# A change to a kernel

A Trainium2 kernel in raw Bass. Each change is traced through the code before it is run; then its result is given, and at the end why.

## The inputs

From the reference program:

~~~python
kernel_name = 'mk_cond_resid_d2_seqx_r4_7a098a'
~~~

The reference program's inputs, by name, type and shape:

~~~text
x: float32 [8, 256, 256]
cond_8: float32 [8, 8]
L0_cond_W_base: float32 [256, 256]
L0_cond_b_base: float32 [256]
L0_cond_As: float32 [8, 16, 256]
L0_cond_Bs: float32 [8, 256, 16]
L1_cond_skill_gate: float32 [8, 256, 1024]
L1_cond_skill_up: float32 [8, 256, 1024]
L1_cond_skill_down: float32 [8, 1024, 256]
L1_cond_shared_gate: float32 [256, 1024]
L1_cond_shared_up: float32 [256, 1024]
L1_cond_shared_down: float32 [1024, 256]
~~~

## The kernel

This version passes the check below. Lines that stand in the diff are not repeated here, as marked.

~~~python
from contextlib import ExitStack
import concourse.bass as bass
from concourse import mybir
def cond_resid_kernel(nc, x, small, base_wT, experts, shared, outT, B, E):
    F32, F32R, BF16, U32 = mybir.dt.float32, mybir.dt.float32r, mybir.dt.bfloat16, mybir.dt.uint32
    ALU, ACT, AX = mybir.AluOpType, mybir.ActivationFunctionType, mybir.AxisListType
    P = 128
    H, T = x.shape[0] // B, x.shape[1]
    KH = H // P
    ITEMS = 2
    PT = ITEMS * T
    IC = KH * T
    PAIRS = B // ITEMS
    CHUNKS = shared.shape[0] // P
    CW = shared.shape[1]
    QUARTERS = experts.shape[0] // (E * P)
    QC = CHUNKS // QUARTERS
    QW = QC * CW
    ROUTED = ITEMS * 2 * QUARTERS
    PER_S = ROUTED // CHUNKS
    STEPS = CHUNKS + ROUTED
# ... lines 22 to 30 stand in the diff
    RAW = 4
# ... lines 32 to 46 stand in the diff
        def sb(name, shape, dt=F32):
            return ctx.enter_context(nc.sbuf_tensor(name, shape, dt))
        def sem(name):
            return ctx.enter_context(nc.semaphore(name))
# ... lines 51 to 70 stand in the diff
        top_e = sb("top_e", [P, B, TOP], U32)
        share, share_mix, route_w = (sb(n, [P, B, 2]) for n in ("share", "share_mix", "route_w"))
        idle = sb("idle", [P, T], BF16)
        s_raw = sb("s_raw", [P, CW])
        s_hi, s_lo = sb("s_hi", [P, CHUNKS, CW], F32R), sb("s_lo", [P, CHUNKS, CW], F32R)
        w_raw = sb("w_raw", [P, RAW, QW])
        w_hi, w_lo = sb("w_hi", [P, SPLIT, QW], F32R), sb("w_lo", [P, SPLIT, QW], F32R)
        gelu = sb("gelu", [P, 2, PT])
        hid = sb("hid", [P, 2, PT])
        sb("hid_offset", [P, 48])
        hid_hi, hid_lo = sb("hid_hi", [P, HB, PT], F32R), sb("hid_lo", [P, HB, PT], F32R)
        y = sb("y", [P, KH, PT])
        def bank(name):
            return ctx.enter_context(nc.psum_tensor(name, [P, PT], F32))
        gate_ps = [bank(f"gate_ps{i}") for i in range(2)]
        up_ps = [bank(f"up_ps{i}") for i in range(2)]
# ... lines 87 to 95 stand in the diff
        routing = sem("routing")
        shifted_exp = sem("shifted_exp")
        top_done = sem("top_done")
        chosen = sem("chosen")
# ... lines 100 to 111 stand in the diff
        hid_done, hid_hi_done, hid_lo_done = sem("hid_done"), sem("hid_hi_done"), sem("hid_lo_done")
        down_done = sem("down_done")
        out_ready = sem("out_ready")
        y_done = sem("y_done")
        y_stored = [sem(f"y_stored{m}") for m in range(KH)]
        last_y_done, last_y_stored = sem("last_y_done"), sem("last_y_stored")
        x_v = x.rearrange("(b k p) t -> p (b k) t", p=P, k=KH)
        outT_v = outT.rearrange("(k p) t -> p k t", p=P)
        def out_of(it, i, m):
# ... lines 121 to 126 stand in the diff
            return tile[:, cols(parity(it) * (ITEMS * IC) + i * IC, IC)]
        def x1_chunk(tile, it, i, k):
            return tile[:, cols(parity(it) * (ITEMS * IC) + i * IC + k * T, T)]
        def x1_pair(tile, it, k):
            v = tile[:].rearrange("p (n t) -> p n t", t=T)
            start = parity(it) * (ITEMS * KH) + k
            if isinstance(start, int):
                return v[:, start:start + (ITEMS - 1) * KH + 1:KH, :]
            return v[:, bass.DynSlice(start, ITEMS, KH), :]
        def cols(start, n):
            return slice(start, start + n) if isinstance(start, int) else bass.ds(start, n)
        block = ctx.enter_context(nc.Block())
        @block.sync
# ... lines 140 to 153 stand in the diff
                    sp.dma_start(outT_v[:, m, cols(it * PT, PT)], y[:, m, :]).then_inc(y_stored[m], 16)
            def load_pair(it, first=False, last=False):
                for r in range(ROUTED):
                    if r == RAW + AHEAD and not first:
                        store_y(it - 1)
                    if r == RAW and not last:
# ... lines 160 to 181 stand in the diff
            load_pair(PAIRS - 1, last=True)
            last = (PAIRS - 1) * PT
            sp.wait_ge(last_y_done, KH)
            sp.dma_start(outT_v[:, :, last:last + T], y[:, :, 0:T]).then_inc(last_y_stored, 16)
            for m in range(KH):
                sp.wait_ge(last_y_done, KH + m + 1)
                sp.dma_start(outT_v[:, m, last + T:last + PT], y[:, m, T:PT]).then_inc(last_y_stored, 16)
            for m in range(KH):
                sp.wait_ge(y_stored[m], 16 * (PAIRS - 1))
            sp.wait_ge(last_y_stored, 16 * (1 + KH))
        @block.gpsimd
# ... lines 193 to 206 stand in the diff
                if earlier(it):
                    act.wait_ge(lora_ready, it * ITEMS)
# ... lines 209 to 217 stand in the diff
                act.wait_ge(w0_done, it * ITEMS + (i + 1))
                if earlier(it):
                    act.wait_ge(l0_ready, it * ITEMS)
                nc.scalar.activation(w0_hi[:, i, :], w0[:, i, :], ACT.Copy).then_inc(w0_hi_done, 1)
# ... lines 222 to 249 stand in the diff
                    if not first or s >= HB:
                        act.wait_ge(down_done, it * STEPS + (s - HB + 1))
                    nc.scalar.activation(hid_hi[:, s % HB, :], hid[:, s % 2, :], ACT.Copy).then_inc(hid_hi_done, 1)
                    if not last:
                        for i in range(ITEMS):
                            if s == X_STEP + i:
                                mixed_b_part(it + 1, i)
                                x_part(it + 1, i)
                            if s == W_STEP + i:
                                w0_part(it + 1, i)
                            if s == X1_STEP + i:
# ... lines 261 to 283 stand in the diff
            pair(PAIRS - 1, last=True)
        @block.vector
        def _(dve):
            route_n = [0]
            def link(ins):
                route_n[0] += 1
                ins.then_inc(routing, 1)
                dve.wait_ge(routing, route_n[0])
            def over_e(t):
                return t[:].broadcast_to([P, B, E])
            def route_shift():
                link(nc.vector.tensor_reduce(top_logit[:], logits, AX.X, ALU.max))
                link(nc.vector.tensor_tensor(shifted[:], logits, over_e(top_logit), ALU.subtract))
            def softmax():
                dve.wait_ge(shifted_exp, 1)
                link(nc.vector.tensor_reduce(total[:], shifted[:], AX.X, ALU.add))
                link(nc.vector.reciprocal(total[:], total[:]))
                link(nc.vector.tensor_tensor(prob[:], shifted[:], over_e(total), ALU.mult))
            def choose(items):
                for b in items:
                    nc.vector.max(top[:, b, :], prob[:, b, :]).then_inc(top_done, 1)
                for b in items:
                    dve.wait_ge(top_done, b + 1)
                    nc.vector.max_index(top_e[:, b, :], top[:, b, :], prob[:, b, :]).then_inc(chosen, 1)
            def weigh():
                link(nc.vector.tensor_tensor(both[:], top[:, :, 0:1], top[:, :, 1:2], ALU.add))
                link(nc.vector.reciprocal(both[:], both[:]))
                link(nc.vector.tensor_tensor(share[:], top[:, :, 0:2], both[:].broadcast_to([P, B, 2]), ALU.mult))
                link(nc.vector.tensor_scalar(share_mix[:], share[:], 1.0 - MIX, None, ALU.mult))
                link(nc.vector.scalar_tensor_tensor(route_w[:], share[:], MIX, share_mix[:], ALU.mult, ALU.add))
            weight_of = route_w[:].rearrange("p b n -> p (b n)")
            def lo_part(out, value, hi):
                return nc.vector.tensor_tensor(out, value, hi.bitcast(F32), ALU.subtract)
            def x_part(it, i):
# ... lines 318 to 333 stand in the diff
            def w0_part(it, i):
                dve.wait_ge(w0_hi_done, it * ITEMS + (i + 1))
                lo_part(w0_lo[:, i, :], w0[:, i, :], w0_hi[:, i, :]).then_inc(w0_lo_done, 1)
            def x1_make(it, i):
                dve.wait_ge(l0_ready, it * ITEMS + (i + 1))
                for m in range(KH):
# ... lines 340 to 352 stand in the diff
            def last_residual(i, m):
                it = PAIRS - 1
                if i < ITEMS - 1:
                    dve.wait_ge(down_done, it * STEPS + LAST_OF_FIRST_ITEM + 1)
                elif m < KH - 1:
                    dve.wait_ge(out_ready, it * (KH - 1) + (m + 1))
                else:
                    dve.wait_ge(down_done, it * STEPS + STEPS)
                if i == 0:
                    dve.wait_ge(y_stored[m], 16 * it)
                nc.vector.tensor_tensor(y[:, m, i * T:(i + 1) * T], out_of(it, i, m), x1_chunk(x1, it, i, m), ALU.add) \
                  .then_inc(last_y_done, 1)
            def residual(it, m):
                if m < KH - 1:
                    dve.wait_ge(out_ready, it * (KH - 1) + (m + 1))
                else:
                    dve.wait_ge(down_done, it * STEPS + STEPS)
                if earlier(it):
                    dve.wait_ge(y_stored[m], 16 * it)
                nc.vector.tensor_tensor(y[:, m, :].rearrange("p (i t) -> p i t", t=T),
# ... lines 373 to 381 stand in the diff
                        ins = nc.vector.tensor_tensor(hid[:, s % 2, :], gelu[:, s % 2, :], up_ps[s % 2][:], ALU.mult)
                    else:
                        w = weight_of[:, cols(it * 4 + n // QUARTERS, 1)]
                        ins = nc.vector.scalar_tensor_tensor(hid[:, s % 2, :], gelu[:, s % 2, :], w, up_ps[s % 2][:],
                                                             ALU.mult, ALU.mult)
                    ins.then_inc(hid_done, 1)
# ... lines 388 to 396 stand in the diff
                        quarter_part(it + 1, n + AHEAD - ROUTED)
                    dve.wait_ge(hid_hi_done, it * STEPS + (s + 1))
                    lo_part(hid_lo[:, s % HB, :], hid[:, s % 2, :], hid_hi[:, s % HB, :]).then_inc(hid_lo_done, 1)
# ... lines 400 to 406 stand in the diff
                                w0_make(it + 1, i)
                                w0_part(it + 1, i)
# ... lines 409 to 440 stand in the diff
            pair(PAIRS - 1, last=True)
            for i in range(ITEMS):
                for m in range(KH):
                    last_residual(i, m)
        @block.tensor
        def _(pe):
            def product(out, w, x, start, stop, items_share_bank=False):
                (wh, wl), (xh, xl) = w, x
                nc.tensor.matmul(out, wl, xh, start=start, stop=False, skip_group_check=items_share_bank)
                nc.tensor.matmul(out, wh, xl, start=False, stop=False, skip_group_check=items_share_bank)
                return nc.tensor.matmul(out, wh, xh, start=False, stop=stop, skip_group_check=items_share_bank)
            def lora(it):
                if earlier(it):
                    pe.wait_ge(x1_done, it * ITEMS)
                for i in range(ITEMS):
                    pe.wait_ge(mixed_b_hi_done, it * ITEMS + (i + 1))
                    pe.wait_ge(mixed_b_lo_done, it * ITEMS + (i + 1))
                    b = slice(i * H, (i + 1) * H)
                    for k in range(KH):
                        a = slice(k * P, (k + 1) * P)
                        ins = product(l0_ps[i][:, k * H:(k + 1) * H], (a_hi[:, a], a_lo[:, a]),
                                      (mixed_b_hi[:, b], mixed_b_lo[:, b]), True, True)
                    ins.then_inc(lora_ready, 1)
# ... lines 464 to 470 stand in the diff
                        for k in range(KH):
                            w = slice(k * H + m * P, k * H + (m + 1) * P)
                            c = slice(i * IC + k * T, i * IC + (k + 1) * T)
                            ins = product(l0_ps[i][:, m * T:(m + 1) * T], (w0_hi[:, i, w], w0_lo[:, i, w]),
# ... lines 475 to 481 stand in the diff
                         lambda k, i=i: (x1_chunk(x1_hi, it, i, k), x1_chunk(x1_lo, it, i, k))) for i in range(ITEMS)]
                i = n // (2 * QUARTERS)
                return w_hi[:, n % SPLIT, :], w_lo[:, n % SPLIT, :], [
# ... lines 485 to 512 stand in the diff
                    for ps, which, ready in ((gate_ps, GATE, gate_ready), (up_ps, UP, up_ready)):
                        for k in range(KH):
                            w = slice(which + k * P, which + (k + 1) * P)
                            ins = product(ps[0][:, i * T:(i + 1) * T], (s_hi[:, 0, w], s_lo[:, 0, w]),
                                          (x1_chunk(x1_hi, 0, i, k), x1_chunk(x1_lo, 0, i, k)), k == 0, k == KH - 1)
# ... lines 518 to 524 stand in the diff
                    hi, lo = s_hi[:, n, :], s_lo[:, n, :]
                    products = [(0, i * T, i) for i in range(ITEMS)]
                else:
                    i = n // (2 * QUARTERS)
                    hi, lo = w_hi[:, n % SPLIT, :], w_lo[:, n % SPLIT, :]
                    products = [(c * CW, c * T, i) for c in range(QC)]
                for m in range(KH):
                    if s == 0 and earlier(it):
                        pe.wait_ge(y_done, it * KH + (m + 1 - KH))
                    for n, (chunk, from_col, i) in enumerate(products):
                        w = slice(chunk + DOWN + m * P, chunk + DOWN + (m + 1) * P)
                        h = slice(from_col, from_col + T)
                        ins = product(out_of(it, i, m), (hi[:, w], lo[:, w]),
                                      (hid_hi[:, s % HB, h], hid_lo[:, s % HB, h]),
                                      s == 0 and (n == 0 or it == PAIRS - 1), False,
                                      items_share_bank=True)
                    if m == KH - 1:
                        ins.then_inc(down_done, 1)
                    elif s == STEPS - 1:
                        ins.then_inc(out_ready, 1)
            def pair(it, first=False, last=False):
                for s in range(STEPS):
                    if first and s == 0:
                        first_gate_up()
                    else:
                        gate_up(it, s, first)
                    if s >= LAG:
                        down(it, s - LAG)
                    elif not first:
                        down(it - 1, s - LAG + STEPS)
                    if not last:
                        if s == LORA_STEP:
                            lora(it + 1)
                        if s == L0_STEP:
                            layer0(it + 1)
            def keep_busy(n):
                for _ in range(n):
                    nc.tensor.matmul(out_ps[0][:, 0:T], idle[:, 0:P], idle[:], start=True, stop=True)
            pe.wait_ge(idle_set, 1)
            keep_busy(WARM)
            pe.wait_ge(a_hi_done, 1)
            pe.wait_ge(a_lo_done, 1)
# ... lines 567 to 572 stand in the diff
            pair(PAIRS - 1, last=True)
            for s in range(STEPS - LAG, STEPS):
                down(PAIRS - 1, s)
def kernel(**inputs):
    import numpy as np
    import concourse.bacc as bacc
    from concourse.bass_utils import run_bass_kernel_spmd
    P = 128
    a = {k: np.asarray(v) for k, v in inputs.items()}
    B, T, H = a["x"].shape
    E, R, C = a["L0_cond_As"].shape
    I = a["L1_cond_shared_gate"].shape[1]
    K, CH, QUARTERS = H // P, I // P, 4
    def chunks(gate, up, down):
        n = gate.shape[0]
        g, u = (w.reshape(n, K, P, CH, P).transpose(0, 3, 2, 1, 4).reshape(n, CH, P, K * P) for w in (gate, up))
        return np.concatenate([g, u, down.reshape(n, CH, P, H)], axis=3)
    w = chunks(a["L1_cond_skill_gate"], a["L1_cond_skill_up"], a["L1_cond_skill_down"])
    QC = CH // QUARTERS
    w = w.reshape(E, QUARTERS, QC, P, 3 * H).transpose(0, 1, 3, 2, 4).reshape(E * QUARTERS * P, QC * 3 * H)
    s = chunks(*(a[f"L1_cond_shared_{n}"][None] for n in ("gate", "up", "down"))).reshape(CH * P, 3 * H)
# ... lines 594 to 603 stand in the diff
        "experts": w,
        "shared": s,
    }
    arrays = {k: np.ascontiguousarray(v) for k, v in arrays.items()}
    nc = bacc.Bacc("TRN2", target_bir_lowering=False, num_devices=1)
    args = [nc.dram_tensor(k, v.shape, mybir.dt.from_np(v.dtype), kind="ExternalInput").ap()
            for k, v in arrays.items()]
    out = nc.dram_tensor("outT", (H, B * T), mybir.dt.float32, kind="ExternalOutput").ap()
    cond_resid_kernel(nc, *args, out, B, E)
    r = run_bass_kernel_spmd(nc, [arrays], core_ids=[0])
    return np.ascontiguousarray(r.results[0]["outT"].T).reshape(B, T, H)
~~~

## The check

Each version is built for the chip and then run in the instruction-level simulator with its race detector on. The run must end, and the outputs must be finite and agree with the reference within bounds. A version can fail by a data race, a semaphore race, a deadlock, NaN or inf, wrong values, a read of memory that it has not written, or a refusal by the build. The simulator fills memory that was never written with NaN and refuses most reads of bytes that still belong to an earlier tile. The race detector takes semaphore waits and drains, with what follows from them, as order. Queue order serves between TensorE's matmuls and transposes, except in the row-tile case below; on another engine it does not order a compute instruction's write after an earlier compute instruction's read, whatever the distance. It also counts as data races, when nothing orders them, two engines on one PSUM bank and 32-partition quadrant, reads included; two matmuls from different row tiles of one tiling mode into one bank and quadrant; and two Pool instructions in which different Q7 cores both read or both write the same 16 partitions, the cores being counted from each operand's start partition. A wait on an engine's compute instruction covers its earlier compute instructions. Most reads of SBUF or PSUM bytes last written under another tensor's name are refused, padding included.

## Change 1, to the kernel above

~~~diff
--- before.py
+++ after.py
@@ -22,9 +22,9 @@
     LORA_SCALE = 32.0 / 16.0
     MIX = 1.0 / 12.0
     GATE, UP, DOWN = 0, H, 2 * H
-    BIAS_AT, MIX_AT, LOGITS_AT = 0, KH, KH + B
-    A_AT = LOGITS_AT + B * E
-    B_AT = A_AT + H
+    MIX_AT, A_AT, BIAS_AT = 0, B, B + H
+    LOGITS_AT = BIAS_AT + KH
+    B_AT = LOGITS_AT + B * E
     assert small.shape == (P, B_AT + H) and PT == 512 and QC * T == PT and CW == 3 * H
     LAG = 2
     HB = 3
@@ -32,15 +32,21 @@
     SPLIT = 4
     AHEAD = 2
     TOP = 8
-    WARM, WARM_BETWEEN = 18, 28
+    WARM, WARM_BETWEEN, WARM_LAYER0 = 16, 10, 16
     X_STEP, LORA_STEP, W_STEP, L0_STEP, X1_STEP = 3, 6, 8, 11, 13
-    def step_of(r):
-        return (PER_S + 1) * (r // PER_S) + 1 + r % PER_S
+    def kinds_of(it):
+        return FIRST_KINDS if isinstance(it, int) and it == 0 else KINDS
+    def step_of(it, r):
+        return kinds_of(it).index((False, r))
     def earlier(it):
         return not isinstance(it, int) or it >= 1
     KINDS = []
     for j in range(CHUNKS):
         KINDS += [(True, j)] + [(False, j * PER_S + i) for i in range(PER_S)]
+    FIRST_KINDS = [(True, 0), (True, 1)]
+    for j in range(CHUNKS):
+        FIRST_KINDS += [(False, j * PER_S + i) for i in range(PER_S)] + [(True, j + 2)] * (j + 2 < CHUNKS)
+    assert len(KINDS) == len(FIRST_KINDS) == STEPS
     LAST_OF_FIRST_ITEM = max(s for s, (is_shared, n) in enumerate(KINDS) if is_shared or n < 2 * QUARTERS)
     ctx = ExitStack()
     with ctx:
@@ -51,20 +57,19 @@
         x_in = sb("x_in", [P, ITEMS * IC])
         x_hi, x_lo = sb("x_hi", [P, ITEMS * IC], F32R), sb("x_lo", [P, ITEMS * IC], F32R)
         small_in = sb("small_in", [P, B_AT + H])
-        bias, mix = small_in[:, BIAS_AT:MIX_AT], sb("mix", [P, B])
-        a_raw, b_raw = small_in[:, A_AT:B_AT], small_in[:, B_AT:B_AT + H]
+        bias, mix = small_in[:, BIAS_AT:LOGITS_AT], sb("mix", [P, B])
+        a_raw, b_raw = small_in[:, A_AT:BIAS_AT], small_in[:, B_AT:B_AT + H]
         sb("a_offset", [P, 16])
         a_hi, a_lo = sb("a_hi", [P, H], F32R), sb("a_lo", [P, H], F32R)
         sb("mixed_b_offset", [P, 48])
         mixed_b_hi, mixed_b_lo = sb("mixed_b_hi", [P, 2 * H], F32R), sb("mixed_b_lo", [P, 2 * H], F32R)
         base = sb("base", [P, KH * H])
         w0 = sb("w0", [P, 2, KH * H])
-        mixed_b = w0[:, 0, :]
         w0_hi, w0_lo = sb("w0_hi", [P, 2, KH * H], F32R), sb("w0_lo", [P, 2, KH * H], F32R)
         x1 = sb("x1", [P, 2 * ITEMS * IC])
         x1_hi, x1_lo = sb("x1_hi", [P, 2 * ITEMS * IC], F32R), sb("x1_lo", [P, 2 * ITEMS * IC], F32R)
         table = sb("table", [P, 4])
-        logits = small_in[:, LOGITS_AT:A_AT].rearrange("p (b e) -> p b e", e=E)
+        logits = small_in[:, LOGITS_AT:B_AT].rearrange("p (b e) -> p b e", e=E)
         shifted, prob = sb("shifted", [P, B, E]), sb("prob", [P, B, E])
         top_logit, total, both = (sb(n, [P, B, 1]) for n in ("top_logit", "total", "both"))
         top = sb("top", [P, B, TOP])
@@ -87,9 +92,12 @@
         out_ps = [bank(f"out_ps{m}") for m in range(KH)]
         l0_ps = [bank(f"l0_ps{i}") for i in range(ITEMS)]
         small_loaded = sem("small_loaded")
+        a_loaded = sem("a_loaded")
         base_loaded = sem("base_loaded")
+        first_x_loaded = [sem(f"first_x_loaded{i}") for i in range(ITEMS)]
         x_loaded = sem("x_loaded")
-        s_loaded = sem("s_loaded")
+        s_loaded, second_s_loaded = sem("s_loaded"), sem("second_s_loaded")
+        first_half_w_loaded = sem("first_half_w_loaded")
         w_loaded = [sem(f"w_loaded{i}") for i in range(RAW)]
         idle_set = sem("idle_set")
         table_set = sem("table_set")
@@ -100,12 +108,15 @@
         mix_scaled = sem("mix_scaled")
         a_hi_done, a_lo_done = sem("a_hi_done"), sem("a_lo_done")
         x_hi_done, x_lo_done = sem("x_hi_done"), sem("x_lo_done")
-        mixed_b_done = sem("mixed_b_done")
+        first_x_lo_done = sem("first_x_lo_done")
         mixed_b_hi_done, mixed_b_lo_done = sem("mixed_b_hi_done"), sem("mixed_b_lo_done")
         lora_ready = sem("lora_ready")
         w0_done, w0_hi_done, w0_lo_done = sem("w0_done"), sem("w0_hi_done"), sem("w0_lo_done")
         l0_ready = sem("l0_ready")
+        first_half_x1_done = sem("first_half_x1_done")
         x1_done, x1_hi_done, x1_lo_done = sem("x1_done"), sem("x1_hi_done"), sem("x1_lo_done")
+        first_s_lo_done = sem("first_s_lo_done")
+        first_half_w_hi_done, first_half_w_lo_done = sem("first_half_w_hi_done"), sem("first_half_w_lo_done")
         s_hi_done, s_lo_done = sem("s_hi_done"), sem("s_lo_done")
         w_hi_done, w_lo_done = sem("w_hi_done"), sem("w_lo_done")
         gate_ready, up_ready, gelu_done = sem("gate_ready"), sem("up_ready"), sem("gelu_done")
@@ -121,6 +132,8 @@
             if isinstance(it, int) and it == PAIRS - 1 and i == ITEMS - 1:
                 return l0_ps[m][:, 0:T]
             return out_ps[m][:, i * T:(i + 1) * T]
+        def s_raw_of(j):
+            return w_raw[:, RAW - 1, 0:CW] if j == 1 else s_raw[:]
         def parity(it):
             return it % 2 if isinstance(it, int) else it & 1
         def x1_item(tile, it, i):
@@ -140,14 +153,19 @@
         def _(sp):
             numbers = top_e[:].rearrange("p b n -> p (b n)")
             def load_x(it):
-                if earlier(it):
-                    sp.wait_ge(x1_done, it * ITEMS)
+                sp.wait_ge(x1_done, it * ITEMS)
                 sp.dma_start(x_in[:].rearrange("p (n t) -> p n t", t=T),
                              x_v[:, cols(it * (ITEMS * KH), ITEMS * KH), :]).then_inc(x_loaded, 16)
+            def load_first_x(i):
+                sp.dma_start(x_in[:, i * IC:(i + 1) * IC].rearrange("p (k t) -> p k t", t=T),
+                             x_v[:, i * KH:(i + 1) * KH, :]).then_inc(first_x_loaded[i], 16)
             def load_shared(j):
-                if j >= 1:
-                    sp.wait_ge(s_lo_done, j)
-                sp.dma_start(s_raw[:], shared[j * P:(j + 1) * P, :]).then_inc(s_loaded, 16)
+                if j == 2:
+                    sp.wait_ge(first_s_lo_done, 1)
+                elif j >= 3:
+                    sp.wait_ge(s_lo_done, j - 1)
+                sp.dma_start(s_raw_of(j), shared[j * P:(j + 1) * P, :]) \
+                  .then_inc(second_s_loaded if j == 1 else s_loaded, 16)
             def store_y(it):
                 for m in range(KH):
                     sp.wait_ge(y_done, it * KH + (m + 1))
@@ -160,22 +178,34 @@
                         load_x(it + 1)
                     item, choice = r // (2 * QUARTERS), r // QUARTERS % 2
                     if r % QUARTERS == 0:
-                        if first:
-                            sp.wait_ge(chosen, ITEMS if r == 0 else B)
+                        if first and r == 0:
+                            sp.wait_ge(chosen, 1)
+                        elif first and item > 0:
+                            sp.wait_ge(chosen, B)
                         e = sp.value_load(numbers[0:1, cols(it * (ITEMS * TOP) + item * TOP + choice, 1)],
                                           min_val=0, max_val=E - 1)
                         row = sp.snap(e * (QUARTERS * P))
                     if not first or r >= RAW:
                         sp.wait_ge(w_lo_done, it * ROUTED + (r - RAW + 1))
-                    sp.dma_start(w_raw[:, r % RAW, :], experts[bass.ds(row + (r % QUARTERS) * P, P), :]) \
-                      .then_inc(w_loaded[r % RAW], 16)
-                    if first and r % PER_S == PER_S - 1 and 1 + r // PER_S < CHUNKS:
-                        load_shared(1 + r // PER_S)
-            sp.dma_start(small_in[:], small).then_inc(small_loaded, 16)
-            load_x(0)
+                    elif r == RAW - 1:
+                        sp.wait_ge(s_lo_done, 1)
+                    if first and r == 0:
+                        sp.dma_start(w_raw[:, 0, 0:CW], experts[bass.ds(row, P), 0:CW]) \
+                          .then_inc(first_half_w_loaded, 16)
+                        sp.dma_start(w_raw[:, 0, CW:QW], experts[bass.ds(row, P), CW:QW]).then_inc(w_loaded[0], 16)
+                    else:
+                        sp.dma_start(w_raw[:, r % RAW, :], experts[bass.ds(row + (r % QUARTERS) * P, P), :]) \
+                          .then_inc(w_loaded[r % RAW], 16)
+                    if first and r % PER_S == PER_S - 1 and 2 + r // PER_S < CHUNKS:
+                        load_shared(2 + r // PER_S)
+            sp.dma_start(small_in[:, 0:BIAS_AT], small[:, 0:BIAS_AT]).then_inc(a_loaded, 16)
+            sp.dma_start(small_in[:, BIAS_AT:], small[:, BIAS_AT:]).then_inc(small_loaded, 16)
             sp.dma_start(base[:].rearrange("p (k n) -> p k n", k=KH), base_wT.rearrange("(k p) n -> p k n", p=P)) \
               .then_inc(base_loaded, 16)
+            for i in range(ITEMS):
+                load_first_x(i)
             load_shared(0)
+            load_shared(1)
             load_pair(0, first=True)
             with sp.Fori(1, PAIRS - 1) as it:
                 load_pair(it)
@@ -193,14 +223,13 @@
         def _(pool):
             nc.gpsimd.memset(table[:], 0.0).then_inc(table_set, 1)
             nc.gpsimd.memset(idle[:], 0.0).then_inc(idle_set, 1)
-            for i in range(ITEMS):
-                pool.wait_ge(x_hi_done, i + 1)
-                c = slice(i * IC, (i + 1) * IC)
-                nc.gpsimd.tensor_tensor(x_lo[:, c], x_in[:, c], x_hi[:, c].bitcast(F32), ALU.subtract) \
-                  .then_inc(x_lo_done, 1)
+            pool.wait_ge(x_hi_done, 1)
+            nc.gpsimd.tensor_tensor(x_lo[:, 0:IC], x_in[:, 0:IC], x_hi[:, 0:IC].bitcast(F32), ALU.subtract) \
+              .then_inc(first_x_lo_done, 1)
             pool.wait_ge(s_hi_done, 1)
+            pool.wait_ge(routing, 5)
             nc.gpsimd.tensor_tensor(s_lo[:, 0, :], s_raw[:], s_hi[:, 0, :].bitcast(F32), ALU.subtract) \
-              .then_inc(s_lo_done, 1)
+              .then_inc(first_s_lo_done, 1)
         @block.scalar
         def _(act):
             def mixed_b_part(it, i):
@@ -209,9 +238,11 @@
                 nc.scalar.activation(mixed_b_hi[:, i * H:(i + 1) * H], b_raw, ACT.Copy,
                                      scale=mix[:, cols(it * ITEMS + i, 1)]).then_inc(mixed_b_hi_done, 1)
             def x_part(it, i):
-                act.wait_ge(x_loaded, 16 * (it + 1))
                 if earlier(it):
+                    act.wait_ge(x_loaded, 16 * it)
                     act.wait_ge(l0_ready, it * ITEMS)
+                else:
+                    act.wait_ge(first_x_loaded[i], 16)
                 nc.scalar.activation(x_hi[:, i * IC:(i + 1) * IC], x_in[:, i * IC:(i + 1) * IC], ACT.Copy) \
                   .then_inc(x_hi_done, 1)
             def w0_part(it, i):
@@ -222,28 +253,48 @@
             def x1_part(it, i):
                 act.wait_ge(x1_done, it * ITEMS + (i + 1))
                 nc.scalar.activation(x1_item(x1_hi, it, i), x1_item(x1, it, i), ACT.Copy).then_inc(x1_hi_done, 1)
+            def first_x1_part(i):
+                for k in range(KH):
+                    act.wait_ge(x1_done if k == KH - 1 else first_half_x1_done, i + 1)
+                    ins = nc.scalar.activation(x1_chunk(x1_hi, 0, i, k), x1_chunk(x1, 0, i, k), ACT.Copy)
+                ins.then_inc(x1_hi_done, 1)
             def shared_part(j):
-                act.wait_ge(s_loaded, 16 * (j + 1))
-                nc.scalar.activation(s_hi[:, j, :], s_raw[:], ACT.Copy).then_inc(s_hi_done, 1)
+                if j == 1:
+                    act.wait_ge(second_s_loaded, 16)
+                else:
+                    act.wait_ge(s_loaded, 16 * max(j, 1))
+                nc.scalar.activation(s_hi[:, j, :], s_raw_of(j), ACT.Copy).then_inc(s_hi_done, 1)
+            def first_quarter_part():
+                act.wait_ge(first_half_w_loaded, 16)
+                nc.scalar.activation(w_hi[:, 0, 0:CW], w_raw[:, 0, 0:CW], ACT.Copy).then_inc(first_half_w_hi_done, 1)
+                act.wait_ge(w_loaded[0], 16)
+                nc.scalar.activation(w_hi[:, 0, CW:QW], w_raw[:, 0, CW:QW], ACT.Copy).then_inc(w_hi_done, 1)
             def quarter_part(it, r, known_free=False):
                 act.wait_ge(w_loaded[r % RAW], it * (16 * ROUTED // RAW) + 16 * (r // RAW + 1))
                 if r >= SPLIT:
-                    act.wait_ge(down_done, it * STEPS + (step_of(r - SPLIT) + 1))
+                    act.wait_ge(down_done, it * STEPS + (step_of(it, r - SPLIT) + 1))
                 elif not known_free:
-                    act.wait_ge(down_done, it * STEPS + (step_of(r - SPLIT + ROUTED) + 1 - STEPS))
+                    act.wait_ge(down_done, it * STEPS + (step_of(it - 1, r - SPLIT + ROUTED) + 1 - STEPS))
                 nc.scalar.activation(w_hi[:, r % SPLIT, :], w_raw[:, r % RAW, :], ACT.Copy).then_inc(w_hi_done, 1)
             def pair(it, first=False, last=False):
-                for s, (is_shared, n) in enumerate(KINDS):
+                for s, (is_shared, n) in enumerate(kinds_of(it)):
                     act.wait_ge(gate_ready, it * STEPS + (s + 1))
                     if not first or s >= 2:
                         act.wait_ge(hid_done, it * STEPS + (s - 1))
                     nc.scalar.activation(gelu[:, s % 2, :], gate_ps[s % 2][:], ACT.Gelu_apprx_tanh) \
                       .then_inc(gelu_done, 1)
-                    if is_shared:
-                        if first and n + 1 < CHUNKS:
-                            shared_part(n + 1)
+                    if first and s == 0:
+                        first_quarter_part()
+                    elif first and s + AHEAD < STEPS:
+                        next_shared, next_n = FIRST_KINDS[s + AHEAD]
+                        if next_shared:
+                            shared_part(next_n)
+                        else:
+                            quarter_part(it, next_n, known_free=True)
+                    elif is_shared:
+                        pass
                     elif n + AHEAD < ROUTED:
-                        quarter_part(it, n + AHEAD, known_free=first)
+                        quarter_part(it, n + AHEAD)
                     elif not last:
                         quarter_part(it + 1, n + AHEAD - ROUTED)
                     act.wait_ge(hid_done, it * STEPS + (s + 1))
@@ -261,23 +312,23 @@
                                 x1_part(it + 1, i)
             act.wait_ge(table_set, 1)
             nc.scalar.activation(table[:, 0:1], table[:, 1:2], ACT.Exp)
-            act.wait_ge(small_loaded, 16)
+            act.wait_ge(a_loaded, 16)
             nc.scalar.activation(a_hi[:], a_raw, ACT.Copy).then_inc(a_hi_done, 1)
             act.wait_ge(mix_scaled, 1)
+            act.wait_ge(small_loaded, 16)
             for i in range(ITEMS):
                 mixed_b_part(0, i)
             x_part(0, 0)
             act.wait_ge(routing, 2)
             nc.scalar.activation(shifted[:], shifted[:], ACT.Exp).then_inc(shifted_exp, 1)
+            for i in range(ITEMS):
+                w0_part(0, i)
             x_part(0, 1)
-            for i in range(ITEMS):
-                w0_part(0, i)
             shared_part(0)
             nc.scalar.activation(table[:, 2:3], table[:, 3:4], ACT.Gelu_apprx_tanh)
-            x1_part(0, 0)
-            quarter_part(0, 0, known_free=True)
-            x1_part(0, 1)
-            quarter_part(0, 1, known_free=True)
+            for i in range(ITEMS):
+                first_x1_part(i)
+            shared_part(1)
             pair(0, first=True)
             with act.Fori(1, PAIRS - 1) as it:
                 pair(it)
@@ -318,16 +369,12 @@
                 dve.wait_ge(x_hi_done, it * ITEMS + (i + 1))
                 c = slice(i * IC, (i + 1) * IC)
                 lo_part(x_lo[:, c], x_in[:, c], x_hi[:, c]).then_inc(x_lo_done, 1)
-            def mixed_b_make(it, i):
-                if earlier(it):
-                    dve.wait_ge(w0_hi_done, it * ITEMS)
-                nc.vector.tensor_scalar(mixed_b[:, i * H:(i + 1) * H], b_raw, mix[:, cols(it * ITEMS + i, 1)], None,
-                                        ALU.mult).then_inc(mixed_b_done, 1)
             def mixed_b_part(it, i):
-                dve.wait_ge(mixed_b_done, it * ITEMS + (i + 1))
                 dve.wait_ge(mixed_b_hi_done, it * ITEMS + (i + 1))
                 c = slice(i * H, (i + 1) * H)
-                lo_part(mixed_b_lo[:, c], mixed_b[:, c], mixed_b_hi[:, c]).then_inc(mixed_b_lo_done, 1)
+                nc.vector.scalar_tensor_tensor(mixed_b_lo[:, c], b_raw, mix[:, cols(it * ITEMS + i, 1)],
+                                               mixed_b_hi[:, c].bitcast(F32), ALU.mult, ALU.subtract) \
+                  .then_inc(mixed_b_lo_done, 1)
             def w0_make(it, i):
                 dve.wait_ge(lora_ready, it * ITEMS + (i + 1))
                 nc.vector.tensor_tensor(w0[:, i, :], l0_ps[i][:], base[:], ALU.add).then_inc(w0_done, 1)
@@ -340,13 +387,21 @@
                     ins = nc.vector.scalar_tensor_tensor(
                         x1_chunk(x1, it, i, m), l0_ps[i][:, m * T:(m + 1) * T], bias[:, m:m + 1],
                         x_in[:, i * IC + m * T:i * IC + (m + 1) * T], ALU.add, ALU.add)
-                ins.then_inc(x1_done, 1)
+                    if m == KH - 1:
+                        ins.then_inc(x1_done, 1)
+                    elif not earlier(it):
+                        ins.then_inc(first_half_x1_done, 1)
             def x1_part(it, i):
                 dve.wait_ge(x1_hi_done, it * ITEMS + (i + 1))
                 lo_part(x1_item(x1_lo, it, i), x1_item(x1, it, i), x1_item(x1_hi, it, i)).then_inc(x1_lo_done, 1)
             def shared_part(j):
                 dve.wait_ge(s_hi_done, j + 1)
-                lo_part(s_lo[:, j, :], s_raw[:], s_hi[:, j, :]).then_inc(s_lo_done, 1)
+                lo_part(s_lo[:, j, :], s_raw_of(j), s_hi[:, j, :]).then_inc(s_lo_done, 1)
+            def first_quarter_part():
+                dve.wait_ge(first_half_w_hi_done, 1)
+                lo_part(w_lo[:, 0, 0:CW], w_raw[:, 0, 0:CW], w_hi[:, 0, 0:CW]).then_inc(first_half_w_lo_done, 1)
+                dve.wait_ge(w_hi_done, 1)
+                lo_part(w_lo[:, 0, CW:QW], w_raw[:, 0, CW:QW], w_hi[:, 0, CW:QW]).then_inc(w_lo_done, 1)
             def quarter_part(it, r):
                 dve.wait_ge(w_hi_done, it * ROUTED + (r + 1))
                 lo_part(w_lo[:, r % SPLIT, :], w_raw[:, r % RAW, :], w_hi[:, r % SPLIT, :]).then_inc(w_lo_done, 1)
@@ -373,9 +428,11 @@
                                         out_ps[m][:].rearrange("p (i t) -> p i t", t=T), x1_pair(x1, it, m),
                                         ALU.add).then_inc(y_done, 1)
             def pair(it, first=False, last=False):
-                for s, (is_shared, n) in enumerate(KINDS):
+                for s, (is_shared, n) in enumerate(kinds_of(it)):
                     dve.wait_ge(gelu_done, it * STEPS + (s + 1))
                     dve.wait_ge(up_ready, it * STEPS + (s + 1))
+                    if first and s == 2:
+                        weigh()
                     if not first or s >= 2:
                         dve.wait_ge(hid_lo_done, it * STEPS + (s - 1))
                     if is_shared:
@@ -388,9 +445,16 @@
                     if s == LAG - 1 and not first:
                         for m in range(KH):
                             residual(it - 1, m)
-                    if is_shared:
-                        if first and n + 1 < CHUNKS:
-                            shared_part(n + 1)
+                    if first and s == 0:
+                        first_quarter_part()
+                    elif first and s + AHEAD < STEPS:
+                        next_shared, next_n = FIRST_KINDS[s + AHEAD]
+                        if next_shared:
+                            shared_part(next_n)
+                        else:
+                            quarter_part(it, next_n)
+                    elif is_shared:
+                        pass
                     elif n + AHEAD < ROUTED:
                         quarter_part(it, n + AHEAD)
                     elif not last:
@@ -400,7 +464,6 @@
                     if not last:
                         for i in range(ITEMS):
                             if s == X_STEP + i:
-                                mixed_b_make(it + 1, i)
                                 mixed_b_part(it + 1, i)
                                 x_part(it + 1, i)
                             if s == W_STEP + i:
@@ -409,32 +472,30 @@
                             if s == X1_STEP + i:
                                 x1_make(it + 1, i)
                                 x1_part(it + 1, i)
-            dve.wait_ge(small_loaded, 16)
-            nc.vector.tensor_scalar(mix[:], small_in[:, MIX_AT:LOGITS_AT], LORA_SCALE, None, ALU.mult) \
+            dve.wait_ge(a_loaded, 16)
+            nc.vector.tensor_scalar(mix[:], small_in[:, MIX_AT:A_AT], LORA_SCALE, None, ALU.mult) \
               .then_inc(mix_scaled, 1)
-            dve.wait_ge(mix_scaled, 1)
-            for i in range(ITEMS):
-                mixed_b_make(0, i)
             dve.wait_ge(a_hi_done, 1)
             lo_part(a_lo[:], a_raw, a_hi[:]).then_inc(a_lo_done, 1)
-            mixed_b_part(0, 0)
+            dve.wait_ge(mix_scaled, 1)
+            for i in range(ITEMS):
+                mixed_b_part(0, i)
+            dve.wait_ge(small_loaded, 16)
             route_shift()
-            mixed_b_part(0, 1)
+            dve.wait_ge(base_loaded, 16)
+            for i in range(ITEMS):
+                w0_make(0, i)
+            for i in range(ITEMS):
+                w0_part(0, i)
+            x_part(0, 1)
             softmax()
-            choose(range(ITEMS))
-            dve.wait_ge(base_loaded, 16)
-            w0_make(0, 0)
-            w0_make(0, 1)
-            w0_part(0, 0)
-            w0_part(0, 1)
-            choose(range(ITEMS, B))
+            choose([0])
             for i in range(ITEMS):
                 x1_make(0, i)
             for i in range(ITEMS):
                 x1_part(0, i)
-            quarter_part(0, 0)
-            weigh()
-            quarter_part(0, 1)
+            shared_part(1)
+            choose(range(1, B))
             pair(0, first=True)
             with dve.Fori(1, PAIRS - 1) as it:
                 pair(it)
@@ -464,7 +525,10 @@
             def layer0(it):
                 for i in range(ITEMS):
                     pe.wait_ge(x_hi_done, it * ITEMS + (i + 1))
-                    pe.wait_ge(x_lo_done, it * ITEMS + (i + 1))
+                    if it == 0 and i == 0:
+                        pe.wait_ge(first_x_lo_done, 1)
+                    else:
+                        pe.wait_ge(x_lo_done, it * ITEMS + i)
                     pe.wait_ge(w0_hi_done, it * ITEMS + (i + 1))
                     pe.wait_ge(w0_lo_done, it * ITEMS + (i + 1))
                     for m in range(KH):
@@ -475,7 +539,7 @@
                                           (x_hi[:, c], x_lo[:, c]), k == 0, k == KH - 1)
                     ins.then_inc(l0_ready, 1)
             def step_products(it, s):
-                is_shared, n = KINDS[s]
+                is_shared, n = kinds_of(it)[s]
                 if is_shared:
                     return s_hi[:, n, :], s_lo[:, n, :], [
                         (0, slice(i * T, (i + 1) * T),
@@ -485,28 +549,35 @@
                     (c * CW, slice(c * T, (c + 1) * T),
                      lambda k: (x1_chunk(x1_hi, it, i, k), x1_chunk(x1_lo, it, i, k))) for c in range(QC)]
             def gate_up(it, s, first):
-                is_shared, n = KINDS[s]
+                is_shared, n = kinds_of(it)[s]
                 if s == 0:
                     pe.wait_ge(x1_hi_done, it * ITEMS + ITEMS)
                     pe.wait_ge(x1_lo_done, it * ITEMS + ITEMS)
-                if not is_shared:
+                in_halves = first and not is_shared and n == 0
+                if in_halves:
+                    pe.wait_ge(first_half_w_hi_done, 1)
+                    pe.wait_ge(first_half_w_lo_done, 1)
+                elif not is_shared:
                     pe.wait_ge(w_hi_done, it * ROUTED + (n + 1))
                     pe.wait_ge(w_lo_done, it * ROUTED + (n + 1))
                 elif first:
                     pe.wait_ge(s_hi_done, n + 1)
-                    pe.wait_ge(s_lo_done, n + 1)
+                    pe.wait_ge(s_lo_done, n)
                 hi, lo, groups = step_products(it, s)
                 for ps, which, ready, free in ((gate_ps, GATE, gate_ready, gelu_done), (up_ps, UP, up_ready, hid_done)):
                     if not first or s >= 2:
                         pe.wait_ge(free, it * STEPS + (s - 1))
                     for at, out, x in groups:
+                        if in_halves and which == GATE and at > 0:
+                            pe.wait_ge(w_hi_done, 1)
+                            pe.wait_ge(w_lo_done, 1)
                         for k in range(KH):
                             w = slice(at + which + k * P, at + which + (k + 1) * P)
                             ins = product(ps[s % 2][:, out], (hi[:, w], lo[:, w]), x(k), k == 0, k == KH - 1)
                     ins.then_inc(ready, 1)
             def first_gate_up():
                 pe.wait_ge(s_hi_done, 1)
-                pe.wait_ge(s_lo_done, 1)
+                pe.wait_ge(first_s_lo_done, 1)
                 for i in range(ITEMS):
                     pe.wait_ge(x1_hi_done, i + 1)
                     pe.wait_ge(x1_lo_done, i + 1)
@@ -518,7 +589,7 @@
                         if i == ITEMS - 1:
                             ins.then_inc(ready, 1)
             def down(it, s):
-                is_shared, n = KINDS[s]
+                is_shared, n = kinds_of(it)[s]
                 pe.wait_ge(hid_hi_done, it * STEPS + (s + 1))
                 pe.wait_ge(hid_lo_done, it * STEPS + (s + 1))
                 if is_shared:
@@ -567,6 +638,7 @@
             lora(0)
             keep_busy(WARM_BETWEEN)
             layer0(0)
+            keep_busy(WARM_LAYER0)
             pair(0, first=True)
             for it in range(1, PAIRS - 1):
                 pair(it)
@@ -594,10 +666,10 @@
     arrays = {
         "x": a["x"].transpose(0, 2, 1).reshape(B * H, T),
         "small": np.concatenate([
+            np.repeat(a["cond_8"].T, R, axis=0),
+            a["L0_cond_As"].reshape(E * R, C),
             a["L0_cond_b_base"].reshape(K, P).T,
-            np.repeat(a["cond_8"].T, R, axis=0),
             np.tile(a["cond_8"].reshape(1, B * E), (P, 1)),
-            a["L0_cond_As"].reshape(E * R, C),
             a["L0_cond_Bs"].transpose(0, 2, 1).reshape(E * R, H),
         ], axis=1),
         "base_wT": a["L0_cond_W_base"].T,
~~~

### Trace

1. Hunks in order.
- Column order of `small`: MIX, A, BIAS, LOGITS, B; the host concatenation changes at the end.
- `kinds_of`, `FIRST_KINDS` and `step_of(it, r)`: a different step order for pair 0.
- `mixed_b`, which aliased `w0[:, 0]`, goes, with `mixed_b_done`.
- New semaphores: `a_loaded`, `first_x_loaded[2]`, `second_s_loaded`, `first_half_w_loaded`, `first_x_lo_done`, `first_half_x1_done`, `first_s_lo_done`, `first_half_w_hi_done`, `first_half_w_lo_done`.
- `s_raw_of(1)` is `w_raw[:, 3, 0:CW]`.
- SP: split loads of small, x and quarter 0; shared 1 goes early.
- Pool: x_lo of item 0 only, then s_lo of chunk 0 after routing 5.
- ACT and DVE: reordered prologue, split x1 and quarter 0, `weigh` at s == 2.
- PE: new waits, and `keep_busy(WARM_LAYER0)` on `out_ps[0]`.

2. Shapes. PT = 512 gives T = 256; QC = 2; H = 256, KH = 2 fits `l0_ps` of 512 columns; QUARTERS = 4, so CHUNKS = 8, ROUTED = 16, PER_S = 2, STEPS = 24. FIRST_KINDS is S0 S1 R0 R1 S2 R2 R3 S3 R4 R5 S4 R6 R7 S5 R8 R9 S6 R10 R11 S7 R12 R13 R14 R15: 24 entries, so the assert holds. Both lists end in R14, R15 at 22 and 23.

3. Do the columns match the host? The device order is B, H, KH, B*E, H. The host writes repeated cond (B), As, bias (K), tiled cond (B*E), Bs. They agree, and the slices `MIX_AT:A_AT`, `A_AT:BIAS_AT`, `BIAS_AT:LOGITS_AT`, `LOGITS_AT:B_AT` name the right fields. The two DMAs meet at BIAS_AT without overlap.

4. Does each reader of small wait for its half? ACT a_hi and DVE mix wait `a_loaded`. ACT `mixed_b_part` waits `small_loaded`. DVE `mixed_b_part(0, i)` reads b_raw before DVE's own `small_loaded` wait, but it waits `mixed_b_hi_done`, which ACT raises only after `act.wait_ge(small_loaded, 16)`. Logits and bias come after DVE's own wait. All are ordered.

5. Is the new mixed_b_lo legal and right? `scalar_tensor_tensor` takes b_raw, a [P,1] mix column and mixed_b_hi, all SBUF from partition 0, so the quadrant hang of the Trainium skill's VectorE page does not arise. It gives b*mix - hi. DVE has waited `mix_scaled`. The overwrite in later pairs follows ACT's `lora_ready` wait through mixed_b_hi_done.

6. The removed make waited w0_hi_done. Does `w0_make(it+1)` now race old readers of w0? It waits lora_ready; PE `lora` waits x1_done of the previous pair, which follows l0_ready, which follows w0_hi_done and w0_lo_done. The chain covers both readers.

7. x of pair 0. ACT waits `first_x_loaded[i]`. Pool writes x_lo item 0 after x_hi_done 1; DVE `x_part(0, 1)` writes item 1 after x_hi_done 2 and takes x_lo_done to 1. PE waits first_x_lo_done 1, then x_lo_done 0*2+1 = 1. Pair 1: waits 2 and 3, and DVE has raised 2 and 3. `load_x(1)` waits x1_done 2, which passes through layer0 and so through Pool's read; x_loaded becomes 16, and ACT waits 16*1. Counts are right.

8. Prologue cycle? DVE: mixed_b, route_shift (routing 2), w0_make, w0_part, x_part(0,1), softmax, choose([0]), x1. ACT: mixed_b, x_hi 0, exp after routing 2, w0_hi, x_hi 1, s_hi 0, x1_hi, s_hi 1. w0_make needs PE lora, which needs only a and mixed_b; w0_lo needs ACT after exp, already enabled. Softmax needs shifted_exp, issued earlier by ACT. Pool's routing 5 is reached by 2 + 3 links of softmax. The order has no cycle.

9. Split x1. For KH = 2, m = 0 raises first_half_x1_done and m = 1 raises x1_done, once per item. ACT reads chunk 0 after i+1 of the first and chunk 1 after i+1 of the second. x1_hi_done sits on the second activation, so it covers both for DVE and PE.

10. Shared 1 in w_raw slot 3. Load 1 raises second_s_loaded; ACT waits it, DVE lo waits s_hi_done 2 and raises s_lo_done 1. Load r = 3 waits `s_lo_done, 1`, hence after both reads. Bytes 0:CW were written by the DMA under w_raw's own name, so there is no stale read.

11. s_raw reuse. Load 2 waits first_s_lo_done 1, which Pool raises after s_hi_done 1, hence after ACT's read. ACT waits s_loaded 16*max(j,1): 16, 32 for j = 2, 48 for j = 3, matching DMAs 0, 2, 3. Load 3 waits s_lo_done 2, that is S2. PE asks s_lo_done n: S1 needs 1, S7 needs 7.

12. Can SP stall the pair? After r = 3 it waits S2's lo, made at s = 2, needing of the quarters only R0 and R1 loaded. Generally, after r = 2k+1 it waits S(k+1), index 3k+1, made at s = 3k-1; the quarters made by then, up to R(2k-1), are already loaded. Middle trip k = 3: S4 is made at s = 8 and needs R5, loaded. Last, k = 5: S6 at s = 14, R9 loaded. `load_x(1)` comes before r = 4; ACT wants it at s = 3, after DVE's s = 2 work. Progress holds.

13. Quarter 0 in halves. The first half raises its own semaphores, the second raises w_loaded[0] to 16 and w_hi_done, w_lo_done to 1. PE multiplies at = 0 after the half waits, at = CW after both full waits, and the up and down products follow. r = 4 reloads slot 0 after w_lo_done 1, and ACT then waits w_loaded[0] 32.

14. Split-slot reuse across pairs, since the dynamic loop cannot know that pair 0 differs. In pair 0, s = 22 calls quarter_part(1, 0): step_of(0, 12) = 20, wait 21; s = 23: step 21, wait 22. PE does down 20 and 21 after gate_up 22 and 23, whose inputs exist. Inside the loop at it = 1, `it - 1` is no int, so KINDS is used for r = 14 and 15: steps 22 and 23, the same in both lists. The waits are 23 and 24, met by down in pair 1's s = 0 and 1. This closes on the shared tail.

15. Routing. `chosen` 1 precedes item 0's value loads (entries 0 and 1 of top_e item 0, one max_index); item 1 waits B. choose(range(1,B)) raises top_done to B with waits at each b+1, so `weigh` at s = 2 sees every top. Its five links finish before the first route_w use, also at s = 2. It reads only SBUF.

16. keep_busy after layer0 writes out_ps[0] with start=True before any down. The PSUM page says start clears the whole bank's bits; down(0, 0) starts again at n == 0 and item 1 overwrites clear bits. No other engine touches that bank then. SBUF allocation does not grow; about nine net semaphores join the count.

17. Weighing: no fault appears. The riskiest access is r = 3's load over shared 1 in slot 3, closed by `elif r == RAW - 1: sp.wait_ge(s_lo_done, 1)`; next is the pair boundary, closed by equal tails. The forecast is that it will pass.

Verdict before the run: it passes the check (chance of passing: 92 in 100).

### Result

The version passed the check.

## Why change 1 passed

A near version failed with a semaphore race:

~~~text
SemaphoreRace: Activation (I-700) waits for semaphore $106 s_loaded >= 16, which can be met by SP (I-57) (incremented it to 16) and also by SP (I-58) (incremented it to 32): on hardware the wait may pass after either.
~~~

From that version to this one:

~~~diff
--- before.py
+++ after.py
@@ -97,5 +97,5 @@
         first_x_loaded = [sem(f"first_x_loaded{i}") for i in range(ITEMS)]
         x_loaded = sem("x_loaded")
-        s_loaded = sem("s_loaded")
+        s_loaded, second_s_loaded = sem("s_loaded"), sem("second_s_loaded")
         first_half_w_loaded = sem("first_half_w_loaded")
         w_loaded = [sem(f"w_loaded{i}") for i in range(RAW)]
@@ -165,5 +165,6 @@
                 elif j >= 3:
                     sp.wait_ge(s_lo_done, j - 1)
-                sp.dma_start(s_raw_of(j), shared[j * P:(j + 1) * P, :]).then_inc(s_loaded, 16)
+                sp.dma_start(s_raw_of(j), shared[j * P:(j + 1) * P, :]) \
+                  .then_inc(second_s_loaded if j == 1 else s_loaded, 16)
             def store_y(it):
                 for m in range(KH):
@@ -259,5 +260,8 @@
                 ins.then_inc(x1_hi_done, 1)
             def shared_part(j):
-                act.wait_ge(s_loaded, 16 * (j + 1))
+                if j == 1:
+                    act.wait_ge(second_s_loaded, 16)
+                else:
+                    act.wait_ge(s_loaded, 16 * max(j, 1))
                 nc.scalar.activation(s_hi[:, j, :], s_raw_of(j), ACT.Copy).then_inc(s_hi_done, 1)
             def first_quarter_part():
~~~

The easiest place to break is the early load of shared chunk 1. SP now issues `load_shared(0)` and `load_shared(1)` with no wait between them, since `load_shared` waits only for j == 2 and j >= 3. In the near version both loads incremented `s_loaded`. The message shows this: Activation's wait for `s_loaded >= 16` could be met by SP I-57 or by SP I-58. These are likely chunks 0 and 1.

The passing version sends chunk 1 to its own semaphore with `second_s_loaded if j == 1 else s_loaded`. ACT waits `second_s_loaded` 16 for chunk 1 and `16 * max(j, 1)` otherwise.

The remaining `s_loaded` increments are ordered with the waits. Chunk 2 waits `first_s_lo_done`. Pool raises that after `s_hi_done` 1, which ACT raises only after its own `s_loaded` 16 wait. Chunk 3 waits `s_lo_done` 2, which follows ACT's wait for 32, and so on.

The rule comes from the message, and the Trainium skill's DMA page agrees: two DMAs in flight must not share a semaphore on which a wait counts only the earlier one, because part counts of the later one can fill the wait of the earlier. The bytes in slot 3 are guarded separately by `elif r == RAW - 1: sp.wait_ge(s_lo_done, 1)`. Chip behaviour is not run.

The trace in hindsight. The forecast was right. Step 11 decided it: it matched 16, 32 and 48 to DMAs 0, 2 and 3 and traced `first_s_lo_done` back through `s_hi_done` 1. Step 10 noted the separate `second_s_loaded`. Neither step asked whether chunks 0 and 1, both in flight, could meet one wait, and step 17 ranked the slot 3 overwrite as riskiest instead. The recount agrees with 24 steps, waits 21 and 22 at the pair boundary, and nine net semaphores.



The pass settles, for the simulator, the prologue order of step 8, the SP progress of step 12 and the pair boundary of step 14.

To carry over. When a load is moved early so that two DMAs are in flight at once, check that they do not both increment a semaphore on which a wait counts only one of them, and that each later increment is ordered after the wait on the earlier value or after the increments which that wait counted.
